# A change to a kernel

A Trainium2 kernel in raw Bass. Each change is traced through the code before it is run; then its result is given, and at the end why.

## The inputs

From the reference program:

~~~python
kernel_name = 'mk_conv_preact_d2_conv_nchw512_r4_0ec2b3'
~~~

The reference program's inputs, by name, type and shape:

~~~text
x: float32 [8, 128, 16, 16]
L0_conv_w_qkv: float32 [384, 128]
L0_conv_w_gate: float32 [4, 128]
L0_conv_b_gate: float32 [4]
L1_conv_W_qkv: float32 [128, 128]
L1_conv_b_qkv: float32 [128]
L1_conv_W_proj: float32 [128, 128]
L1_conv_b_proj: float32 [128]
~~~

## The kernel

This version passes the check below.

~~~python
from contextlib import ExitStack
import concourse.bass as bass
from concourse import mybir
P = 128
B, H, W = 8, 16, 16
N = H * W
DIL = (1, 2, 4, 8)
ND = len(DIL)
CD = P // ND
HEADS = 2
HD = CD // HEADS
KK = 9
PHASES = 2
SLOTS = B // PHASES
QP = N // 4
QR = H // 4
GC = 4
H1 = 4
HD1 = P // H1
PAD = [d if d < 4 else 0 for d in DIL]
ROWS = [H + 2 * p for p in PAD]
EPS = 1e-5
SCALE0 = float(HD) ** -0.5
SCALE1 = float(N) ** -0.5
CENTRE_FIRST = (1, 0, 2)
GB = 2
GROUPS = B // GB
NORM_ON_ACT = (4, 6, 1, 3, 5, 7)
NORM_ON_DVE = (2, 3)
POOL_SUMS = (ND, 2)
RSQRT_AFTER = ((1, 0, 4), (1, 1, 0))
F32 = mybir.dt.float32
BF16 = mybir.dt.bfloat16
ALU = mybir.AluOpType
ACT = mybir.ActivationFunctionType
AX = mybir.AxisListType
W_QKV, W_GATE, W_1T, W_PT, W_B1, W_BP, W_BG, W_END = 0, 384, 388, 516, 644, 645, 646, 650
C_ID, C_GRP, C_RED, C_BLK, C_DIL, C_END = 0, 128, 256, 384, 512, 516
def columns(d, ci):
    co = (ci - 1) * d
    return max(0, -co), min(W, W - co), co
def pieces(s):
    d = DIL[s]
    if PAD[s]:
        return [(3, 0, 1, 0, 0, 0, d, H)]
    return [(1, 1, 0, 0, 0, 0, 0, H), (2, 0, 2, d, -d, 0, d, H - d)]
def row_offsets(s, j):
    if PAD[s]:
        return 0, 3
    return (0 if QR * j >= DIL[s] else 1), (3 if QR * j + DIL[s] < H else 2)
def additions(s):
    pairs = [(3 * ci + 1, 3 * ci + ri) for ci, ri in ((1, 0), (0, 0), (1, 2), (0, 2), (2, 0))]
    pairs += [(4, 1), (7, 8), (4, 7)]
    after = [None, None, 0, 1, None, 3, 4, 6]
    return [(t, a, f) for (t, a), f in zip(pairs, after)]
ADDS = len(additions(0))
ADD_NEEDS = (1, 2, 2, 2, 3, 3, 3, 3)
def valid_rows(s, ri):
    if PAD[s]:
        return 0, H
    ro = (ri - 1) * DIL[s]
    return max(0, -ro), min(H, H - ro)
def view(t, offset, dims, p0=0, parts=P):
    step = t[:].ap[0][0]
    return bass.AP(t, p0 * step + offset, [[step, parts]] + [list(x) for x in dims if x[1] > 1])
def build(nc, x, wpack, consts, selc, out):
    with ExitStack() as ctx:
        def sb(name, shape, dtype=F32):
            return ctx.enter_context(nc.sbuf_tensor(name, shape, dtype))
        def sem(name):
            return ctx.enter_context(nc.semaphore(name))
        xt = sb("xt", [P, B, N])
        xn = sb("xn", [P, B, N])
        wp = sb("wp", [P, W_END])
        cs = sb("cs", [P, C_END])
        sel = sb("sel", [P, 4, ND, P])
        q = sb("q", [P, ND, PHASES, N])
        k = [sb(f"k{s}", [P, PHASES, ROWS[s], W]) for s in range(ND)]
        v = [sb(f"v{s}", [P, PHASES, ROWS[s], W]) for s in range(ND)]
        qk = [sb(f"qk{s}", [P, KK, N]) for s in range(ND)]
        pv = [sb(f"pv{s}", [P, KK, N]) for s in range(ND)]
        acc = sb("acc", [P, PHASES, ND, N])
        shifted = sb("shifted", [P, KK, QP])
        expd = sb("expd", [P, KK, QP])
        prob = sb("prob", [P, PHASES, KK, QP])
        part = [sb(f"part{n}", [P, KK, QP], BF16) for n in range(3)]
        rest = sb("rest", [P, KK, QP])
        sel16 = sb("sel16", [P, 4, ND, P], BF16)
        smax = sb("smax", [P, QP])
        ssum = sb("ssum", [P, QP])
        srec = sb("srec", [P, QP])
        sums = sb("sums", [P, B, 2])
        sums1 = sb("sums1", [P, B, 2])
        gst = sb("gst", [P, B, 2])
        gsq = sb("gsq", [P, B])
        gvar = sb("gvar", [P, B])
        mhalf = sb("mhalf", [P, B])
        rstd = sb("rstd", [P, B])
        nbias = sb("nbias", [P, B])
        warm = sb("warm", [P, 1])
        pooled = sb("pooled", [P, B])
        pexp = sb("pexp", [P, PHASES, P])
        glog = sb("glog", [P, PHASES, ND])
        gsh = sb("gsh", [P, PHASES, ND])
        gex = sb("gex", [P, PHASES, ND])
        gpick = sb("gpick", [P, PHASES, ND])
        gmax = sb("gmax", [P, PHASES])
        minus = sb("minus", [P, 1])
        per_n = sb("per_n", [P, 1])
        signs = sb("signs", [P, 2])
        gtwo = sb("gtwo", [P, PHASES, ND // 2])
        gsum = sb("gsum", [P, PHASES])
        grec = sb("grec", [P, PHASES])
        gsel = sb("gsel", [P, PHASES])
        gate = sb("gate", [P, PHASES])
        x1 = sb("x1", [P, B, N])
        xn1 = sb("xn1", [P, GROUPS, GB, N])
        pT = sb("pT", [P, GROUPS, GB * 2, P])
        amax = sb("amax", [P, GROUPS, GB])
        ash = sb("ash", [P, GROUPS, GB, HD1])
        aex = sb("aex", [P, GROUPS, GB, HD1])
        asum = sb("asum", [P, GROUPS, GB])
        arec = sb("arec", [P, GROUPS, GB])
        ablk = sb("ablk", [P, GROUPS, GB, P])
        mT = sb("mT", [P, GROUPS, GB, P])
        p1 = sb("p1", [P, GROUPS, GB, N])
        ps = ctx.enter_context(nc.psum_tensor("ps", [P, 8, 512], F32))
        SC = (4, 6)
        ST = 7
        PROJ_BANKS = (0, 1, 2, 3, 6)
        IDLE_BANK = 5
        BANK = (4, 6, 0, 2)
        x_loaded = [sem(f"x_loaded{i}") for i in range(4)]
        w_loaded = sem("w_loaded")
        c_loaded = sem("c_loaded")
        grp_loaded = sem("grp_loaded")
        sel_zeroed = sem("sel_zeroed")
        sel_loaded = sem("sel_loaded")
        halo_zeroed = sem("halo_zeroed")
        dve_settled = sem("dve_settled")
        cells_set = sem("cells_set")
        sum_ready = sem("sum_ready")
        square_ready = sem("square_ready")
        gstats_ready = sem("gstats_ready")
        nbias_ready = sem("nbias_ready")
        var_ready = sem("var_ready")
        rstd_ready = sem("rstd_ready")
        pool_settled = sem("pool_settled")
        xn_ready = sem("xn_ready")
        xn_act_ready = sem("xn_act_ready")
        pexp_ready = sem("pexp_ready")
        glog_ready = sem("glog_ready")
        gate_ready = sem("gate_ready")
        gshift_ready = sem("gshift_ready")
        gexp_ready = sem("gexp_ready")
        proj_ready = sem("proj_ready")
        proj_copied = sem("proj_copied")
        qk_ready = sem("qk_ready")
        scores_ready = sem("scores_ready")
        shift_ready = sem("shift_ready")
        exp_ready = sem("exp_ready")
        prob_ready = sem("prob_ready")
        part_ready = [sem(f"part{n}_ready") for n in range(3)]
        rest_ready = sem("rest_ready")
        sel16_ready = sem("sel16_ready")
        spread_ready = sem("spread_ready")
        pv_ready = sem("pv_ready")
        added = sem("added")
        dve_added = sem("dve_added")
        restored = sem("restored")
        xn1_act_ready = sem("xn1_act_ready")
        xn1_ready = sem("xn1_ready")
        pT_ready = sem("pT_ready")
        pT_copied = sem("pT_copied")
        att_ready = sem("att_ready")
        ashift_ready = sem("ashift_ready")
        aexp_ready = sem("aexp_ready")
        ablk_ready = sem("ablk_ready")
        mT_ready = sem("mT_ready")
        mT_copied = sem("mT_copied")
        p1_ready = sem("p1_ready")
        p1_copied = sem("p1_copied")
        fin_ready = sem("fin_ready")
        out_ready = sem("out_ready")
        out_stored = sem("out_stored")
        ident = cs[:, C_ID:C_ID + P]
        def group(g):
            first = PHASES * GB * (g % 2) + g // 2
            return slice(first, first + PHASES * (GB - 1) + 1, PHASES)
        def batch(g, i):
            return group(g).start + PHASES * i
        tiles = []
        for ph in range(PHASES):
            tiles += [(kind, s, ph) for s in range(ND) for kind in (0, 1)] + [(2, s, ph) for s in range(ND)]
        def of_phase(ph):
            return slice(ph, B, PHASES)
        def operands(ph, s, n, target, slot):
            ci, ri = divmod(slot, 3)
            c0, c1, _ = columns(DIL[s], ci)
            r0, r1 = valid_rows(s, ri)
            def rect(t):
                return t.rearrange("p (r c) -> p r c", c=W)[:, r0:r1, c0:c1]
            o = rect(acc[:, ph, s, :] if target == 4 else pv[s][:, target, :])
            a = rect(pv[s][:, 4, :]) if n == 0 and PAD[s] else o
            return o, a, rect(pv[s][:, slot, :])
        block = ctx.enter_context(nc.Block())
        @block.sync
        def _(sp):
            xv = x.rearrange("b c n -> c b n")
            for i in range(4):
                first = B // 2 * (i % 2) + i // 2
                bs = slice(first, first + PHASES + 1, PHASES)
                sp.dma_start(xt[:, bs, :], xv[:, bs, :]).then_inc(x_loaded[i], 16)
            sp.dma_start(wp[:], wpack).then_inc(w_loaded, 16)
            sp.wait_ge(sel_zeroed, 1)
            for j in range(4):
                sp.dma_start(sel[32 * j:32 * j + 32, j, :, :], selc).then_inc(sel_loaded, 16)
            for n in range(B):
                b = batch(n // GB, n % GB)
                sp.wait_ge(out_ready, n + 1)
                sp.dma_start(out[b], x1[:, b, :]).then_inc(out_stored, 16)
            sp.wait_ge(out_stored, 16 * B)
        @block.gpsimd
        def _(pool):
            for cell, value in ((mhalf, -0.5), (minus, -1.0), (per_n, 1.0 / N)):
                nc.gpsimd.memset(cell[:], value).then_inc(cells_set, 1)
            nc.gpsimd.memset(sel[:], 0.0).then_inc(sel_zeroed, 1)
            for s in range(ND):
                if PAD[s]:
                    for t in (k[s], v[s]):
                        for r in (0, PAD[s] + H):
                            last = nc.gpsimd.memset(t[:, :, r:r + PAD[s], :], 0.0)
            last.then_inc(halo_zeroed, 1)
            pool_done = [0]
            def link(ins):
                pool_done[0] += 1
                ins.then_inc(pool_settled, 1)
                pool.wait_ge(pool_settled, pool_done[0])
            pool.wait_ge(cells_set, 3)
            def rsqrt(n, bs):
                pool.wait_ge(var_ready, n + 1)
                nc.gpsimd.tensor_tensor(rstd[:, bs], gvar[:, bs], mhalf[:, bs], ALU.pow).then_inc(rstd_ready, 1)
            for ph in range(PHASES):
                rsqrt(ph, of_phase(ph))
            pool.wait_ge(nbias_ready, PHASES)
            link(nc.gpsimd.tensor_tensor(pooled[:], sums[:, :, 0], view(per_n, 0, [[0, B]]), ALU.mult))
            link(nc.gpsimd.tensor_tensor(pooled[:], pooled[:], rstd[:], ALU.mult))
            link(nc.gpsimd.tensor_tensor(pooled[:], pooled[:], nbias[:], ALU.add))
            for ph in range(PHASES):
                dst = pexp[:, ph, :].rearrange("p (i j h) -> p i j h", j=SLOTS, h=HEADS)
                nc.gpsimd.tensor_copy(dst, view(pooled, ph, [[0, P // (SLOTS * HEADS)], [PHASES, SLOTS], [0, HEADS]])
                                      ).then_inc(pexp_ready, 1)
            pool.wait_ge(gexp_ready, 1)
            pool.wait_ge(c_loaded, 32)
            nc.gpsimd.tensor_tensor(gpick[:], gex[:], view(cs, C_DIL, [[0, PHASES], [1, ND]]), ALU.mult)
            link(nc.gpsimd.tensor_tensor(gtwo[:], gex[:, :, 0:2], gex[:, :, 2:4], ALU.add))
            link(nc.gpsimd.tensor_tensor(gsum[:], gtwo[:, :, 0], gtwo[:, :, 1], ALU.add))
            link(nc.gpsimd.tensor_tensor(grec[:], gsum[:], view(minus, 0, [[0, PHASES]]), ALU.pow))
            link(nc.gpsimd.tensor_tensor(gpick[:, :, 0:2], gpick[:, :, 0:2], gpick[:, :, 2:4], ALU.add))
            link(nc.gpsimd.tensor_tensor(gsel[:], gpick[:, :, 0], gpick[:, :, 1], ALU.add))
            nc.gpsimd.tensor_tensor(gate[:], gsel[:], grec[:], ALU.mult).then_inc(gate_ready, 1)
            base = 0
            for ph in range(PHASES):
                for s in range(POOL_SUMS[ph]):
                    for n, (target, slot, after) in enumerate(additions(s)):
                        chunk = 12 * ph + 3 * s + ADD_NEEDS[n]
                        if n == 0 or ADD_NEEDS[n] > ADD_NEEDS[n - 1]:
                            pool.wait_ge(pv_ready, chunk)
                        if after is not None:
                            pool.wait_ge(added, base + after + 1)
                        o, a, b = operands(ph, s, n, target, slot)
                        nc.gpsimd.tensor_tensor(o, a, b, ALU.add).then_inc(added, 1)
                        if (ph, s, n) in RSQRT_AFTER:
                            g = RSQRT_AFTER.index((ph, s, n))
                            rsqrt(PHASES + g, group(g))
                    base += ADDS
            for g in range(len(RSQRT_AFTER), GROUPS):
                rsqrt(PHASES + g, group(g))
        @block.scalar
        def _(act):
            act.dma_start(cs[:, C_GRP:C_GRP + P], consts[:, C_GRP:C_GRP + P]).then_inc(grp_loaded, 16)
            act.wait_ge(cells_set, 1)
            nc.scalar.activation(warm[:], mhalf[:, 0:1], ACT.Exp)
            def square_sum(n):
                ph, j = divmod(n, SLOTS)
                b = PHASES * j + ph
                act.wait_ge(x_loaded[n // 2], 16)
                nc.scalar.activation(xn1[:, b // GB, b % GB, :], xt[:, b, :], ACT.Square,
                                     accum_out=sums[:, b, 1:2]).then_inc(square_ready, 1)
            def load_consts():
                act.dma_start(cs[:, C_ID:C_ID + P], consts[:, C_ID:C_ID + P]).then_inc(c_loaded, 16)
                act.dma_start(cs[:, C_RED:C_END], consts[:, C_RED:C_END]).then_inc(c_loaded, 16)
            def first_norm(b):
                act.wait_ge(nbias_ready, b % PHASES + 1)
                nc.scalar.activation(xn[:, b, :], xt[:, b, :], ACT.Identity, bias=nbias[:, b:b + 1],
                                     scale=rstd[:, b:b + 1]).then_inc(xn_act_ready, 1)
            def copy_tile(n):
                kind, s, ph = tiles[n]
                if n == 0:
                    act.wait_ge(halo_zeroed, 1)
                act.wait_ge(proj_ready, n + 1)
                src = ps[:, PROJ_BANKS[n % len(PROJ_BANKS)], 0:N]
                if kind == 0:
                    nc.scalar.copy(q[:, s, ph, :], src).then_inc(proj_copied, 1)
                else:
                    dst = (k, v)[kind - 1][s][:, ph, PAD[s]:PAD[s] + H, :]
                    nc.scalar.copy(dst, src.rearrange("p (r c) -> p r c", c=W)).then_inc(proj_copied, 1)
            def gate_exp():
                act.wait_ge(gshift_ready, 1)
                nc.scalar.activation(gex[:], gsh[:], ACT.Exp).then_inc(gexp_ready, 1)
            def softmax_exp(ph):
                act.wait_ge(shift_ready, ph + 1)
                if ph:
                    act.wait_ge(prob_ready, ph)
                nc.scalar.activation(expd[:], shifted[:], ACT.Exp, scale=SCALE0).then_inc(exp_ready, 1)
            def copy_selection(s):
                act.wait_ge(sel_loaded, 64)
                nc.scalar.copy(sel16[:, :, s, :], sel[:, :, s, :]).then_inc(sel16_ready, 1)
            def first_part():
                act.wait_ge(prob_ready, PHASES)
                nc.scalar.copy(part[0][:], prob[:, PHASES - 1]).then_inc(part_ready[0], 1)
            def second_part():
                act.wait_ge(rest_ready, 1)
                nc.scalar.copy(part[1][:], rest[:]).then_inc(part_ready[1], 1)
            def squares(g):
                for i in range(GB):
                    b = batch(g, i)
                    act.wait_ge(sum_ready, B + GB * g + i + 1)
                    nc.scalar.activation(pT[:, g, 2 * i:2 * i + 2, :].rearrange("p t n -> p (t n)"), x1[:, b, :],
                                         ACT.Square, accum_out=sums1[:, b, 1:2]).then_inc(square_ready, 1)
            def norm(g, i):
                act.wait_ge(nbias_ready, PHASES + g + 1)
                b = batch(g, i)
                nc.scalar.activation(xn1[:, g, i, :], x1[:, b, :], ACT.Identity, bias=nbias[:, b:b + 1],
                                     scale=rstd[:, b:b + 1]).then_inc(xn1_act_ready, 1)
            def copy_projection(g, i):
                act.wait_ge(p1_ready, GB * g + i + 1)
                nc.scalar.activation(p1[:, g, i, :], ps[:, BANK[g] + i, 0:N], ACT.Identity,
                                     bias=wp[:, W_B1:W_B1 + 1]).then_inc(p1_copied, 1)
            def copy_pT(g, i):
                act.wait_ge(pT_ready, GB * g + i + 1)
                nc.scalar.copy(pT[:, g, 2 * i:2 * i + 2, :].rearrange("p a n -> p (a n)"),
                               ps[:, BANK[g] + i, 0:N]).then_inc(pT_copied, 1)
            def attention_exp(g):
                act.wait_ge(ashift_ready, g + 1)
                nc.scalar.activation(aex[:, g], ash[:, g], ACT.Exp, scale=SCALE1).then_inc(aexp_ready, 1)
            def copy_fused(g, i):
                act.wait_ge(mT_ready, GB * g + i + 1)
                nc.scalar.copy(mT[:, g, i, :], ps[:, BANK[g] + i, 0:P]).then_inc(mT_copied, 1)
            for n in range(8):
                square_sum(n)
            first_norm(4)
            first_norm(6)
            for n in range(4):
                copy_tile(n)
            first_norm(1)
            first_norm(3)
            copy_tile(4)
            load_consts()
            copy_tile(5)
            copy_tile(6)
            first_norm(5)
            first_norm(7)
            for n in range(7, 11):
                copy_tile(n)
            gate_exp()
            for n in range(11, 18):
                copy_tile(n)
            softmax_exp(0)
            for n in range(18, 24):
                copy_tile(n)
            softmax_exp(1)
            for n in range(1, 4):
                copy_selection(n)
            first_part()
            second_part()
            squares(0)
            squares(1)
            for i in range(2):
                norm(0, i)
            for i in range(2):
                norm(1, i)
            for i in range(2):
                copy_projection(0, i)
            copy_projection(1, 0)
            for i in range(2):
                copy_pT(0, i)
            copy_projection(1, 1)
            for i in range(2):
                copy_pT(1, i)
            attention_exp(0)
            squares(2)
            attention_exp(1)
            copy_fused(0, 0)
            squares(3)
            copy_fused(0, 1)
            copy_fused(1, 0)
            for i in range(2):
                copy_projection(2, i)
            copy_fused(1, 1)
            for i in range(2):
                copy_pT(2, i)
            for i in range(2):
                copy_projection(3, i)
            attention_exp(2)
            for i in range(2):
                copy_pT(3, i)
            copy_fused(2, 0)
            attention_exp(3)
            copy_fused(2, 1)
            for i in range(2):
                copy_fused(3, i)
        @block.vector
        def _(dve):
            settled = [0]
            def link(ins):
                settled[0] += 1
                ins.then_inc(dve_settled, 1)
                dve.wait_ge(dve_settled, settled[0])
            link(nc.vector.memset(signs[:, 0:1], -1.0))
            link(nc.vector.memset(signs[:, 1:2], 1.0))
            t = qk[0][:].rearrange("p (a i) (r c) -> p a (i r) c", i=3, c=W)
            nc.vector.memset(t[:, 0, :, 0:DIL[0]], 0.0)
            link(nc.vector.memset(t[:, 2, :, W - DIL[0]:W], 0.0))
            def norm_variance(n, bs, bank):
                dve.wait_ge(gstats_ready, n + 1)
                count = len(range(B)[bs])
                link(nc.vector.tensor_tensor(gst[:, bs, :], ps[:, bank, 0:2 * count].rearrange("p (b t) -> p b t", t=2),
                                             view(signs, 0, [[0, count], [1, 2]]), ALU.mult))
                link(nc.vector.tensor_tensor(gsq[:, bs], gst[:, bs, 0], gst[:, bs, 0], ALU.mult))
                nc.vector.scalar_tensor_tensor(out=gvar[:, bs], in0=gst[:, bs, 1], scalar=EPS, in1=gsq[:, bs],
                                               op0=ALU.add, op1=ALU.subtract).then_inc(var_ready, 1)
            def norm_bias(n, bs):
                dve.wait_ge(rstd_ready, n + 1)
                nc.vector.tensor_tensor(nbias[:, bs], gst[:, bs, 0], rstd[:, bs], ALU.mult).then_inc(nbias_ready, 1)
            def first_variance(ph):
                norm_variance(ph, of_phase(ph), ST)
            def first_norm_bias(ph):
                norm_bias(ph, of_phase(ph))
            def second_variance(g):
                norm_variance(PHASES + g, group(g), BANK[g])
            def second_norm_bias(g):
                norm_bias(PHASES + g, group(g))
            def channel_sum(n):
                ph, j = divmod(n, SLOTS)
                b = PHASES * j + ph
                dve.wait_ge(x_loaded[n // 2], 16)
                nc.vector.tensor_reduce(sums[:, b, 0:1], xt[:, b, :], AX.X, ALU.add).then_inc(sum_ready, 1)
            def first_norm(b):
                dve.wait_ge(nbias_ready, b % PHASES + 1)
                nc.vector.tensor_scalar(xn[:, b, :], xt[:, b, :], rstd[:, b:b + 1], nbias[:, b:b + 1],
                                        ALU.mult, ALU.add).then_inc(xn_ready, 1)
            def gate_shift():
                dve.wait_ge(glog_ready, 1)
                link(nc.vector.tensor_tensor(glog[:], ps[:, ST, 32:32 + PHASES * ND].rearrange("p (h s) -> p h s", s=ND),
                                             view(wp, W_BG, [[0, PHASES], [1, ND]]), ALU.add))
                link(nc.vector.tensor_reduce(gmax[:], glog[:], AX.X, ALU.max))
                nc.vector.tensor_tensor(gsh[:], glog[:], view(gmax, 0, [[1, PHASES], [0, ND]]),
                                        ALU.subtract).then_inc(gshift_ready, 1)
            def multiply_qk(ph, s, ci):
                if ci == 0:
                    dve.wait_ge(proj_copied, tiles.index((1, s, ph)) + 1)
                if ph and ci == 0:
                    dve.wait_ge(scores_ready, s + 1)
                c0, c1, co = columns(DIL[s], ci)
                for n, ri, dri, r0, dr, a0, da, rows in pieces(s):
                    o = view(qk[s], (3 * ci + ri) * N + r0 * W + c0, [[dri * N + dr * W, n], [W, rows], [1, c1 - c0]])
                    a = view(q, (s * PHASES + ph) * N + r0 * W + c0, [[dr * W, n], [W, rows], [1, c1 - c0]])
                    b = view(k[s], (ph * ROWS[s] + a0) * W + c0 + co, [[da * W, n], [W, rows], [1, c1 - c0]])
                    last = nc.vector.tensor_tensor(o, a, b, ALU.mult)
                if ci == 2:
                    last.then_inc(qk_ready, 1)
            def softmax_shift(ph):
                dve.wait_ge(scores_ready, ND * (ph + 1))
                link(nc.vector.tensor_reduce(smax[:], view(ps, 512 * SC[ph], [[1, QP], [256, 3], [QP, 3]]), AX.XY, ALU.max))
                if ph:
                    dve.wait_ge(exp_ready, ph)
                nc.vector.tensor_tensor(shifted[:].rearrange("p (c r) n -> p c r n", r=3),
                                        view(ps, 512 * SC[ph], [[256, 3], [QP, 3], [1, QP]]),
                                        view(smax, 0, [[0, 3], [0, 3], [1, QP]]), ALU.subtract).then_inc(shift_ready, 1)
            def softmax_divide(ph):
                dve.wait_ge(exp_ready, ph + 1)
                link(nc.vector.tensor_reduce(ssum[:], view(expd, 0, [[1, QP], [QP, KK]]), AX.X, ALU.add))
                link(nc.vector.reciprocal(srec[:], ssum[:]))
                dve.wait_ge(gate_ready, 1)
                nc.vector.scalar_tensor_tensor(out=prob[:, ph, :, :], in0=expd[:], scalar=gate[:, ph:ph + 1],
                                               in1=view(srec, 0, [[0, KK], [1, QP]]), op0=ALU.mult, op1=ALU.mult
                                               ).then_inc(prob_ready, 1)
            def split_rest():
                dve.wait_ge(part_ready[0], 1)
                nc.vector.tensor_tensor(rest[:], prob[:, PHASES - 1], part[0][:], ALU.subtract).then_inc(rest_ready, 1)
            def third_part():
                dve.wait_ge(part_ready[1], 1)
                nc.vector.tensor_tensor(part[2][:], rest[:], part[1][:], ALU.subtract).then_inc(part_ready[2], 1)
            def multiply_pv(ph, s, chunk):
                ci = CENTRE_FIRST[chunk]
                c = 12 * ph + 3 * s + chunk
                if chunk == 0:
                    dve.wait_ge(proj_copied, tiles.index((2, s, ph)) + 1)
                dve.wait_ge(spread_ready, c + 1)
                if ph and chunk == 0:
                    dve.wait_ge(added, ADDS * (s + 1))
                c0, c1, co = columns(DIL[s], ci)
                nc_ = c1 - c0
                for n, ri, dri, r0, dr, a0, da, rows in pieces(s):
                    o = view(pv[s], (3 * ci + ri) * N + r0 * W + c0, [[dri * N + dr * W, n], [W, rows], [1, nc_]])
                    if ci == 1 and n == 1:
                        o = view(acc, (ph * ND + s) * N, [[W, rows], [1, nc_]])
                    a = view(ps, 1024 * (c % 2) + 64 * r0 + W * ri + c0, [[W * dri + 64 * dr, n], [64, rows], [1, nc_]])
                    b = view(v[s], (ph * ROWS[s] + a0) * W + c0 + co, [[da * W, n], [W, rows], [1, nc_]])
                    last = nc.vector.tensor_tensor(o, a, b, ALU.mult)
                last.then_inc(pv_ready, 1)
            def add_neighbours(ph, s):
                done = ADDS * (s - POOL_SUMS[ph])
                for n, (target, slot, after) in enumerate(additions(s)):
                    if n == 0 or ADD_NEEDS[n] > ADD_NEEDS[n - 1]:
                        dve.wait_ge(pv_ready, 12 * ph + 3 * s + ADD_NEEDS[n])
                    if after is not None:
                        dve.wait_ge(dve_added, done + after + 1)
                    o, a, b = operands(ph, s, n, target, slot)
                    nc.vector.tensor_tensor(o, a, b, ALU.add).then_inc(dve_added, 1)
            def first_residual(g):
                for i in range(GB):
                    dve.wait_ge(restored, GB * g + i + 1)
                    b = batch(g, i)
                    nc.vector.scalar_tensor_tensor(out=x1[:, b, :], in0=ps[:, BANK[g] + i, 0:N], scalar=1.0,
                                                   in1=xt[:, b, :], op0=ALU.mult, op1=ALU.add,
                                                   accum_out=sums1[:, b, 0:1]).then_inc(sum_ready, 1)
            def attention_shift(g):
                dve.wait_ge(att_ready, g + 1)
                att = ps[:, BANK[g]:BANK[g] + GB, 0:HD1]
                link(nc.vector.tensor_reduce(amax[:, g], att, AX.X, ALU.max))
                nc.vector.tensor_tensor(ash[:, g], att, view(amax, GB * g, [[1, GB], [0, HD1]]),
                                        ALU.subtract).then_inc(ashift_ready, 1)
            def attention_divide(g):
                dve.wait_ge(aexp_ready, g + 1)
                link(nc.vector.tensor_reduce(asum[:, g], aex[:, g], AX.X, ALU.add))
                link(nc.vector.reciprocal(arec[:, g], asum[:, g]))
                for i in range(GB):
                    nc.vector.scalar_tensor_tensor(out=ablk[:, g, i, :].rearrange("p (h e) -> p h e", h=H1),
                                                   in0=view(aex, (GB * g + i) * HD1, [[0, H1], [1, HD1]]),
                                                   scalar=arec[:, g, i:i + 1], in1=view(cs, C_BLK, [[HD1, H1], [1, HD1]]),
                                                   op0=ALU.mult, op1=ALU.mult).then_inc(ablk_ready, 1)
            def second_residual(g, i):
                dve.wait_ge(fin_ready, GB * g + i + 1)
                b = batch(g, i)
                nc.vector.scalar_tensor_tensor(out=x1[:, b, :], in0=ps[:, BANK[g] + i, 0:N],
                                               scalar=wp[:, W_BP:W_BP + 1], in1=x1[:, b, :], op0=ALU.add,
                                               op1=ALU.add).then_inc(out_ready, 1)
            def norm(g, i):
                b = batch(g, i)
                dve.wait_ge(nbias_ready, PHASES + g + 1)
                nc.vector.tensor_scalar(xn1[:, g, i, :], x1[:, b, :], rstd[:, b:b + 1], nbias[:, b:b + 1],
                                        ALU.mult, ALU.add).then_inc(xn1_ready, 1)
            for n in range(5):
                channel_sum(n)
            first_variance(0)
            for n in range(5, 8):
                channel_sum(n)
            first_norm_bias(0)
            first_norm(0)
            first_norm(2)
            first_variance(1)
            first_norm_bias(1)
            for i in range(3):
                multiply_qk(0, 0, i)
            for i in range(3):
                multiply_qk(0, 1, i)
            for i in range(2):
                multiply_qk(0, 2, i)
            gate_shift()
            multiply_qk(0, 2, 2)
            for i in range(3):
                multiply_qk(0, 3, i)
            for i in range(2):
                multiply_qk(1, 0, i)
            softmax_shift(0)
            multiply_qk(1, 0, 2)
            multiply_qk(1, 1, 0)
            softmax_divide(0)
            for i in range(1, 3):
                multiply_qk(1, 1, i)
            multiply_qk(1, 2, 0)
            for i in range(3):
                multiply_pv(0, 0, i)
            for i in range(1, 3):
                multiply_qk(1, 2, i)
            for i in range(2):
                multiply_pv(0, 1, i)
            for i in range(3):
                multiply_qk(1, 3, i)
            multiply_pv(0, 1, 2)
            for i in range(3):
                multiply_pv(0, 2, i)
            softmax_shift(1)
            for i in range(2):
                multiply_pv(0, 3, i)
            softmax_divide(1)
            multiply_pv(0, 3, 2)
            split_rest()
            for i in range(2):
                multiply_pv(1, 0, i)
            third_part()
            first_residual(0)
            multiply_pv(1, 0, 2)
            multiply_pv(1, 1, 0)
            second_variance(0)
            first_residual(1)
            for i in range(1, 3):
                multiply_pv(1, 1, i)
            second_variance(1)
            for i in range(2):
                multiply_pv(1, 2, i)
            second_norm_bias(0)
            second_norm_bias(1)
            multiply_pv(1, 2, 2)
            multiply_pv(1, 3, 0)
            add_neighbours(1, 2)
            for i in range(1, 3):
                multiply_pv(1, 3, i)
            add_neighbours(1, 3)
            attention_shift(0)
            attention_shift(1)
            first_residual(2)
            attention_divide(0)
            first_residual(3)
            second_variance(2)
            attention_divide(1)
            second_norm_bias(2)
            second_variance(3)
            for i in range(2):
                norm(2, i)
            second_norm_bias(3)
            for i in range(2):
                norm(3, i)
            for i in range(2):
                second_residual(0, i)
            attention_shift(2)
            attention_divide(2)
            attention_shift(3)
            second_residual(1, 0)
            attention_divide(3)
            second_residual(1, 1)
            for i in range(2):
                second_residual(2, i)
            for i in range(2):
                second_residual(3, i)
        @block.tensor
        def _(pe):
            def mm(o, w, m, start=True, stop=True):
                return nc.tensor.matmul(o, w, m, start=start, stop=stop)
            def keep_clock(n, shifted=0):
                if shifted:
                    pe.wait_ge(shift_ready, shifted)
                for _ in range(n):
                    mm(ps[:, IDLE_BANK, 0:P], xt[:, 0, 0:P], xt[:, 0, 0:P])
            def first_stats(ph):
                if ph == 0:
                    pe.wait_ge(grp_loaded, 16)
                else:
                    pe.wait_ge(var_ready, ph)
                pe.wait_ge(sum_ready, SLOTS * (ph + 1))
                pe.wait_ge(square_ready, SLOTS * (ph + 1))
                mm(ps[:, ST, 0:2 * SLOTS].rearrange("p (j t) -> p j t", t=2), cs[:, C_GRP:C_GRP + P],
                   sums[:, of_phase(ph), :]).then_inc(gstats_ready, 1)
            def project(n):
                kind, s, ph = tiles[n]
                if n == 0:
                    pe.wait_ge(w_loaded, 16)
                bank = PROJ_BANKS[n % len(PROJ_BANKS)]
                if n >= len(PROJ_BANKS):
                    pe.wait_ge(proj_copied, n - len(PROJ_BANKS) + 1)
                w0 = W_QKV + P * kind + CD * s
                for j in range(SLOTS):
                    b = PHASES * j + ph
                    if n % (3 * ND) == 0:
                        every = [PHASES * i + h for h in range(PHASES) for i in range(SLOTS)]
                        same = [x for x in every if (x in NORM_ON_ACT) == (b in NORM_ON_ACT)]
                        pe.wait_ge(xn_act_ready if b in NORM_ON_ACT else xn_ready, same.index(b) + 1)
                    last = mm(ps[32 * j:32 * j + 32, bank, 0:N], wp[:, w0:w0 + CD], xn[:, b, :])
                last.then_inc(proj_ready, 1)
            def gate_logits():
                pe.wait_ge(pexp_ready, PHASES)
                pe.wait_ge(var_ready, PHASES)
                for ph in range(PHASES):
                    last = mm(ps[:, ST, 32 + ND * ph:32 + ND * ph + ND], pexp[:, ph, :], wp[:, W_GATE:W_GATE + ND])
                last.then_inc(glog_ready, 1)
            def sum_scores(ph, s):
                if s == 0 and ph:
                    pe.wait_ge(proj_copied, len(tiles))
                    pe.wait_ge(gshift_ready, 1)
                if s == 0 and ph == 0:
                    pe.wait_ge(c_loaded, 32)
                pe.wait_ge(qk_ready, ND * ph + s + 1)
                w = cs[:, C_RED + 32 * s:C_RED + 32 * s + 32]
                for ci, n in ((0, 2), (2, 1)) if s == 0 else ((0, 1), (1, 1), (2, 1)):
                    c0, c1, _ = columns(DIL[s], ci) if s else (0, W, 0)
                    for j in range(4):
                        i0, i1 = row_offsets(s, j)
                        def dims(offset, slot):
                            if s == 0:
                                return [[offset, n], [slot, 3], [1, QP]]
                            return [[slot, i1 - i0], [W, QR], [1, c1 - c0]]
                        o = view(ps, 512 * SC[ph] + 256 * ci + QP * i0 + c0, dims(256, QP), 32 * j, 32)
                        m = view(qk[s], (3 * ci + i0) * N + QP * j + c0, dims(3 * N, N))
                        last = mm(o, w, m, start=(s == 0), stop=(s == ND - 1 and ci > 0))
                last.then_inc(scores_ready, 1)
            def spread(ph, s, chunk):
                ci = CENTRE_FIRST[chunk]
                c = 12 * ph + 3 * s + chunk
                if c % 12 == 0:
                    pe.wait_ge(prob_ready, ph + 1)
                if c == 0:
                    pe.wait_ge(sel_loaded, 64)
                    pe.wait_ge(proj_copied, len(tiles))
                if c >= 2:
                    pe.wait_ge(pv_ready, c - 1)
                split = ph == PHASES - 1 and s > 0
                if split and s == 1 and chunk == 0:
                    pe.wait_ge(sel16_ready, ND - 1)
                    for n in range(3):
                        pe.wait_ge(part_ready[n], 1)
                c0, c1, _ = columns(DIL[s], ci)
                for j in range(4):
                    i0, i1 = row_offsets(s, j)
                    dims = lambda slot, row: [[slot, i1 - i0], [row, QR], [1, c1 - c0]]
                    o = view(ps, 1024 * (c % 2) + 64 * QR * j + W * i0 + c0, dims(W, 64))
                    for n in range(3 if split else 1):
                        if split:
                            w, m = sel16, view(part[n], (3 * ci + i0) * QP + c0, dims(QP, W))
                        else:
                            w, m = sel, view(prob, (ph * KK + 3 * ci + i0) * QP + c0, dims(QP, W))
                        last = mm(o, w[:, j, s, :], m, start=(n == 0), stop=(n == 2 or not split))
                last.then_inc(spread_ready, 1)
            def restore(g):
                ph, first = g // 2, GB * (g % 2)
                if g % 2 == 0:
                    pe.wait_ge(added, ADDS * sum(POOL_SUMS[:ph + 1]))
                    if POOL_SUMS[ph] < ND:
                        pe.wait_ge(dve_added, ADDS * (ND - POOL_SUMS[ph]))
                if ph == 0:
                    pe.wait_ge(shift_ready, g + 1)
                if g == 2:
                    pe.wait_ge(pv_ready, 12 * PHASES)
                for i in range(GB):
                    for s in range(ND):
                        last = mm(ps[32 * s:32 * s + 32, BANK[g] + i, 0:N],
                                  ident[:, 32 * (first + i):32 * (first + i) + 32], acc[:, ph, s, :])
                    last.then_inc(restored, 1)
            def group_stats(g):
                pe.wait_ge(sum_ready, B + GB * (g + 1))
                pe.wait_ge(square_ready, B + GB * (g + 1))
                mm(ps[:, BANK[g], 0:2 * GB].rearrange("p (i t) -> p i t", t=2), cs[:, C_GRP:C_GRP + P],
                   sums1[:, group(g), :]).then_inc(gstats_ready, 1)
            def project_second(g, i):
                if g in NORM_ON_DVE:
                    pe.wait_ge(xn1_ready, GB * (g - NORM_ON_DVE[0]) + i + 1)
                else:
                    pe.wait_ge(xn1_act_ready, GB * g + i + 1)
                mm(ps[:, BANK[g] + i, 0:N], wp[:, W_1T:W_1T + P], xn1[:, g, i, :]).then_inc(p1_ready, 1)
            def transpose(g, i):
                pe.wait_ge(p1_copied, GB * g + i + 1)
                for t in range(2):
                    last = nc.tensor.transpose(ps[:, BANK[g] + i, P * t:P * t + P],
                                               p1[:, g, i, P * t:P * t + P], ident)
                last.then_inc(pT_ready, 1)
            def attention(g):
                for i in range(GB):
                    pe.wait_ge(pT_copied, GB * g + i + 1)
                    for t in range(2):
                        for h in range(H1):
                            w = pT[:, g, 2 * i + t, HD1 * h:HD1 * h + HD1]
                            last = mm(ps[32 * h:32 * h + 32, BANK[g] + i, 0:HD1], w, w,
                                      start=(t == 0), stop=(t == 1))
                last.then_inc(att_ready, 1)
            def fuse(g, i):
                pe.wait_ge(ablk_ready, GB * g + i + 1)
                mm(ps[:, BANK[g] + i, 0:P], ablk[:, g, i, :], wp[:, W_PT:W_PT + P]).then_inc(mT_ready, 1)
            def finish(g, i):
                pe.wait_ge(mT_copied, GB * g + i + 1)
                mm(ps[:, BANK[g] + i, 0:N], mT[:, g, i, :], p1[:, g, i, :]).then_inc(fin_ready, 1)
            pe.wait_ge(x_loaded[0], 16)
            keep_clock(4)
            first_stats(0)
            keep_clock(5)
            first_stats(1)
            for n in range(11):
                project(n)
            gate_logits()
            sum_scores(0, 0)
            project(11)
            project(12)
            sum_scores(0, 1)
            project(13)
            project(14)
            for i in range(2, 4):
                sum_scores(0, i)
            for n in range(15, 24):
                project(n)
            sum_scores(1, 0)
            for i in range(3):
                spread(0, 0, i)
            for i in range(2):
                spread(0, 1, i)
            sum_scores(1, 1)
            spread(0, 1, 2)
            spread(0, 2, 0)
            sum_scores(1, 2)
            for i in range(1, 3):
                spread(0, 2, i)
            sum_scores(1, 3)
            for i in range(3):
                spread(0, 3, i)
            keep_clock(2, 1)
            keep_clock(3, 1)
            for i in range(2):
                spread(1, 0, i)
            restore(0)
            spread(1, 0, 2)
            spread(1, 1, 0)
            group_stats(0)
            restore(1)
            for i in range(1, 3):
                spread(1, 1, i)
            group_stats(1)
            for i in range(3):
                spread(1, 2, i)
            spread(1, 3, 0)
            for i in range(2):
                project_second(0, i)
            for i in range(2):
                project_second(1, i)
            for i in range(2):
                transpose(0, i)
            for i in range(1, 3):
                spread(1, 3, i)
            transpose(1, 0)
            attention(0)
            transpose(1, 1)
            attention(1)
            restore(2)
            restore(3)
            fuse(0, 0)
            group_stats(2)
            finish(0, 0)
            group_stats(3)
            fuse(0, 1)
            for i in range(2):
                fuse(1, i)
            finish(0, 1)
            for i in range(2):
                project_second(2, i)
            project_second(3, 0)
            for i in range(2):
                transpose(2, i)
            project_second(3, 1)
            attention(2)
            for i in range(2):
                transpose(3, i)
            finish(1, 0)
            attention(3)
            for i in range(2):
                fuse(2, i)
            finish(1, 1)
            for i in range(2):
                finish(2, i)
            for i in range(2):
                fuse(3, i)
            for i in range(2):
                finish(3, i)
def kernel(**inputs):
    import numpy as np
    import concourse.bacc as bacc
    from concourse.bass_utils import run_bass_kernel_spmd
    def get(name):
        return np.asarray(inputs[name])
    wpack = np.concatenate([
        get("L0_conv_w_qkv").T, get("L0_conv_w_gate").T, get("L1_conv_W_qkv").T, get("L1_conv_W_proj").T,
        get("L1_conv_b_qkv")[:, None], get("L1_conv_b_proj")[:, None],
        np.broadcast_to(get("L0_conv_b_gate"), (P, ND))], axis=1)
    p = np.arange(P)
    score = np.arange(32)
    head_of = 2 * (p // CD) + p % CD // HD
    reduce_ = np.zeros((P, ND, 32), np.float32)
    for s in range(ND):
        reduce_[p, s, 8 * s + head_of] = 1
    consts = np.concatenate([
        np.eye(P, dtype=np.float32), (p[:, None] // GC == p // GC).astype(np.float32) / (GC * N), reduce_.reshape(P, -1),
        (p[:, None] // HD1 == p // HD1).astype(np.float32),
        (p[:, None] % 32 // 8 == np.arange(ND)).astype(np.float32)], axis=1)
    selc = np.zeros((32, ND, P), np.float32)
    for s in range(ND):
        selc[:, s, :] = score[:, None] == 8 * s + head_of
    arrays = {"x_dram": np.ascontiguousarray(get("x").reshape(B, P, N)),
              "wpack_dram": np.ascontiguousarray(wpack), "consts_dram": np.ascontiguousarray(consts),
              "selc_dram": selc}
    nc = bacc.Bacc("TRN2", target_bir_lowering=False, num_devices=1)
    args = [nc.dram_tensor(n, a.shape, mybir.dt.from_np(a.dtype), kind="ExternalInput").ap() for n, a in arrays.items()]
    out = nc.dram_tensor("out_dram", (B, P, N), F32, kind="ExternalOutput").ap()
    build(nc, *args, out)
    r = run_bass_kernel_spmd(nc, [arrays], core_ids=[0])
    return r.results[0]["out_dram"].reshape(B, P, H, W)
~~~

## The check

Each version is built for the chip and then run in the instruction-level simulator with its race detector on. The run must end, and the outputs must be finite and agree with the reference within bounds. A version can fail by a data race, a semaphore race, a deadlock, NaN or inf, wrong values, a read of memory that it has not written, or a refusal by the build. The simulator fills memory that was never written with NaN and refuses most reads of bytes that still belong to an earlier tile.

## Change 1, to the kernel above

~~~diff
--- before.py
+++ after.py
@@ -30,7 +30,6 @@
 POOL_SUMS = (ND, 2)
 RSQRT_AFTER = ((1, 0, 4), (1, 1, 0))
 F32 = mybir.dt.float32
-BF16 = mybir.dt.bfloat16
 ALU = mybir.AluOpType
 ACT = mybir.ActivationFunctionType
 AX = mybir.AxisListType
@@ -73,7 +72,7 @@
         xn = sb("xn", [P, B, N])
         wp = sb("wp", [P, W_END])
         cs = sb("cs", [P, C_END])
-        sel = sb("sel", [P, 4, ND, P])
+        sel = sb("sel", [P, ND, P])
         q = sb("q", [P, ND, PHASES, N])
         k = [sb(f"k{s}", [P, PHASES, ROWS[s], W]) for s in range(ND)]
         v = [sb(f"v{s}", [P, PHASES, ROWS[s], W]) for s in range(ND)]
@@ -83,9 +82,6 @@
         shifted = sb("shifted", [P, KK, QP])
         expd = sb("expd", [P, KK, QP])
         prob = sb("prob", [P, PHASES, KK, QP])
-        part = [sb(f"part{n}", [P, KK, QP], BF16) for n in range(3)]
-        rest = sb("rest", [P, KK, QP])
-        sel16 = sb("sel16", [P, 4, ND, P], BF16)
         smax = sb("smax", [P, QP])
         ssum = sb("ssum", [P, QP])
         srec = sb("srec", [P, QP])
@@ -134,7 +130,6 @@
         w_loaded = sem("w_loaded")
         c_loaded = sem("c_loaded")
         grp_loaded = sem("grp_loaded")
-        sel_zeroed = sem("sel_zeroed")
         sel_loaded = sem("sel_loaded")
         halo_zeroed = sem("halo_zeroed")
         dve_settled = sem("dve_settled")
@@ -160,9 +155,6 @@
         shift_ready = sem("shift_ready")
         exp_ready = sem("exp_ready")
         prob_ready = sem("prob_ready")
-        part_ready = [sem(f"part{n}_ready") for n in range(3)]
-        rest_ready = sem("rest_ready")
-        sel16_ready = sem("sel16_ready")
         spread_ready = sem("spread_ready")
         pv_ready = sem("pv_ready")
         added = sem("added")
@@ -212,9 +204,8 @@
                 bs = slice(first, first + PHASES + 1, PHASES)
                 sp.dma_start(xt[:, bs, :], xv[:, bs, :]).then_inc(x_loaded[i], 16)
             sp.dma_start(wp[:], wpack).then_inc(w_loaded, 16)
-            sp.wait_ge(sel_zeroed, 1)
             for j in range(4):
-                sp.dma_start(sel[32 * j:32 * j + 32, j, :, :], selc).then_inc(sel_loaded, 16)
+                sp.dma_start(sel[32 * j:32 * j + 32, :, :], selc).then_inc(sel_loaded, 16)
             for n in range(B):
                 b = batch(n // GB, n % GB)
                 sp.wait_ge(out_ready, n + 1)
@@ -224,7 +215,6 @@
         def _(pool):
             for cell, value in ((mhalf, -0.5), (minus, -1.0), (per_n, 1.0 / N)):
                 nc.gpsimd.memset(cell[:], value).then_inc(cells_set, 1)
-            nc.gpsimd.memset(sel[:], 0.0).then_inc(sel_zeroed, 1)
             for s in range(ND):
                 if PAD[s]:
                     for t in (k[s], v[s]):
@@ -313,15 +303,6 @@
                 if ph:
                     act.wait_ge(prob_ready, ph)
                 nc.scalar.activation(expd[:], shifted[:], ACT.Exp, scale=SCALE0).then_inc(exp_ready, 1)
-            def copy_selection(s):
-                act.wait_ge(sel_loaded, 64)
-                nc.scalar.copy(sel16[:, :, s, :], sel[:, :, s, :]).then_inc(sel16_ready, 1)
-            def first_part():
-                act.wait_ge(prob_ready, PHASES)
-                nc.scalar.copy(part[0][:], prob[:, PHASES - 1]).then_inc(part_ready[0], 1)
-            def second_part():
-                act.wait_ge(rest_ready, 1)
-                nc.scalar.copy(part[1][:], rest[:]).then_inc(part_ready[1], 1)
             def squares(g):
                 for i in range(GB):
                     b = batch(g, i)
@@ -370,10 +351,6 @@
             for n in range(18, 24):
                 copy_tile(n)
             softmax_exp(1)
-            for n in range(1, 4):
-                copy_selection(n)
-            first_part()
-            second_part()
             squares(0)
             squares(1)
             for i in range(2):
@@ -486,12 +463,6 @@
                 nc.vector.scalar_tensor_tensor(out=prob[:, ph, :, :], in0=expd[:], scalar=gate[:, ph:ph + 1],
                                                in1=view(srec, 0, [[0, KK], [1, QP]]), op0=ALU.mult, op1=ALU.mult
                                                ).then_inc(prob_ready, 1)
-            def split_rest():
-                dve.wait_ge(part_ready[0], 1)
-                nc.vector.tensor_tensor(rest[:], prob[:, PHASES - 1], part[0][:], ALU.subtract).then_inc(rest_ready, 1)
-            def third_part():
-                dve.wait_ge(part_ready[1], 1)
-                nc.vector.tensor_tensor(part[2][:], rest[:], part[1][:], ALU.subtract).then_inc(part_ready[2], 1)
             def multiply_pv(ph, s, chunk):
                 ci = CENTRE_FIRST[chunk]
                 c = 12 * ph + 3 * s + chunk
@@ -506,7 +477,7 @@
                     o = view(pv[s], (3 * ci + ri) * N + r0 * W + c0, [[dri * N + dr * W, n], [W, rows], [1, nc_]])
                     if ci == 1 and n == 1:
                         o = view(acc, (ph * ND + s) * N, [[W, rows], [1, nc_]])
-                    a = view(ps, 1024 * (c % 2) + 64 * r0 + W * ri + c0, [[W * dri + 64 * dr, n], [64, rows], [1, nc_]])
+                    a = view(ps, 64 * (c % 2) + 128 * r0 + W * ri + c0, [[W * dri + 128 * dr, n], [128, rows], [1, nc_]])
                     b = view(v[s], (ph * ROWS[s] + a0) * W + c0 + co, [[da * W, n], [W, rows], [1, nc_]])
                     last = nc.vector.tensor_tensor(o, a, b, ALU.mult)
                 last.then_inc(pv_ready, 1)
@@ -597,10 +568,8 @@
                 multiply_pv(0, 3, i)
             softmax_divide(1)
             multiply_pv(0, 3, 2)
-            split_rest()
             for i in range(2):
                 multiply_pv(1, 0, i)
-            third_part()
             first_residual(0)
             multiply_pv(1, 0, 2)
             multiply_pv(1, 1, 0)
@@ -715,22 +684,13 @@
                     pe.wait_ge(proj_copied, len(tiles))
                 if c >= 2:
                     pe.wait_ge(pv_ready, c - 1)
-                split = ph == PHASES - 1 and s > 0
-                if split and s == 1 and chunk == 0:
-                    pe.wait_ge(sel16_ready, ND - 1)
-                    for n in range(3):
-                        pe.wait_ge(part_ready[n], 1)
                 c0, c1, _ = columns(DIL[s], ci)
                 for j in range(4):
                     i0, i1 = row_offsets(s, j)
                     dims = lambda slot, row: [[slot, i1 - i0], [row, QR], [1, c1 - c0]]
-                    o = view(ps, 1024 * (c % 2) + 64 * QR * j + W * i0 + c0, dims(W, 64))
-                    for n in range(3 if split else 1):
-                        if split:
-                            w, m = sel16, view(part[n], (3 * ci + i0) * QP + c0, dims(QP, W))
-                        else:
-                            w, m = sel, view(prob, (ph * KK + 3 * ci + i0) * QP + c0, dims(QP, W))
-                        last = mm(o, w[:, j, s, :], m, start=(n == 0), stop=(n == 2 or not split))
+                    o = view(ps, 512 * j + 64 * (c % 2) + W * i0 + c0, dims(W, 128))
+                    m = view(prob, (ph * KK + 3 * ci + i0) * QP + c0, dims(QP, W), 32 * j, 32)
+                    last = mm(o, sel[32 * j:32 * j + 32, s, :], m)
                 last.then_inc(spread_ready, 1)
             def restore(g):
                 ph, first = g // 2, GB * (g % 2)
~~~

### Trace

1. The diff, hunk by hunk.
- `BF16` goes. `sel` shrinks from `[P, 4, ND, P]` to `[P, ND, P]`. `part`, `rest` and `sel16` go.
- Semaphores `sel_zeroed`, `part_ready`, `rest_ready` and `sel16_ready` go.
- SP: the wait on `sel_zeroed` goes; four DMAs write `sel[32*j:32*j+32, :, :]`, each adding 16 to `sel_loaded`.
- Pool: the memset of `sel` goes.
- ACT: `copy_selection`, `first_part`, `second_part` and their calls go.
- DVE: `split_rest` and `third_part` go; the PSUM read `a` in `multiply_pv` gets a new layout.
- PE `spread`: the split path goes. The output becomes `512 * j + 64 * (c % 2) + W * i0 + c0` with row step 128. The operands become 32-partition slices at `32 * j`.

2. `sel` coverage. The DMAs for j = 0..3 write partitions 0-31, 32-63, 64-95 and 96-127, each a full `[32, ND, P]` block equal to the shape of `selc`. Every byte is written, so the memset is not needed. The reader waits with `pe.wait_ge(sel_loaded, 64)` at c = 0, the full 4 × 16. `halo_zeroed` still rides on the last halo memset. No removed name is left in use.

3. Operand legality. `sel[32j:32j+32, s, :]` is the stationary operand, K = 32 and M = 128. The moving operand, `view(prob, ..., 32 * j, 32)`, starts at the same partition. The Trainium skill, "TensorE: Matmul & The Clock Gate", states that the row tile position follows the start partitions of both operands at 0/32/64/96, which these match. The four matmuls are four row tiles, writing banks 0, 1, 2 and 3, one bank each. The largest offset inside a bank is 64 + 16·2 + 128·3 + 15 = 495 < 512, so each output stays in one bank. The old weights were zero outside block j, so contracting over those 32 partitions alone gives the same sum.

4. Address agreement. The writer puts image row r = 4j + rr, slot i, column x at 512j + 128·rr + 64·(c%2) + 16i + x, which is 128r + 64·(c%2) + 16i + x. The reader uses `64 * (c % 2) + 128 * r0 + W * ri + c0` with `[128, rows]`: the same formula. For s = 2 (d = 4), the piece `(2, 0, 2, 4, -4, 0, 4, 12)` starts at row 4, slot 0, and steps 32 − 512 to row 0, slot 2. Slot 0 covers rows 4-15 and slot 2 covers rows 0-11. `row_offsets` writes slot 0 for j ≥ 1 and slot 2 for j ≤ 2, which matches. The layout is right in bytes.

5. Banks per chunk. Before, chunk c used offsets 1024·(c%2) + 0..1023: even chunks banks 0-1, odd chunks banks 2-3. After, every chunk uses banks 0-3 on all 128 partitions, and parity only picks columns 0-47 or 64-111 of each 128-column row. Is the write of chunk c still kept apart from the read of chunk c − 1?

6. The waits, run by hand. `spread` has `if c >= 2: pe.wait_ge(pv_ready, c - 1)`, and `multiply_pv` has `dve.wait_ge(spread_ready, c + 1)` and `last.then_inc(pv_ready, 1)`.
- c = 0: PE waits on `prob_ready` ≥ 1, `sel_loaded` ≥ 64 and `proj_copied` ≥ 24, writes columns 0-47 of banks 0-3, and raises `spread_ready` to 1.
- c = 1: `c % 12 == 0`, `c == 0` and `c >= 2` are all false, so `spread(0, 0, 1)` has no wait and writes columns from 64 in banks 0-3.
- DVE `multiply_pv(0, 0, 0)` waits on `proj_copied` ≥ 9 and `spread_ready` ≥ 1, then reads 16 rows at step 128, that is banks 0-3. Nothing makes it wait for `spread_ready` ≥ 2, and nothing makes chunk 1 wait for `pv_ready` ≥ 1.
- c = 2: waits `pv_ready` ≥ 1, so it follows the read of chunk 0, but not the read of chunk 1.
- c = 12: waits `prob_ready` ≥ 2 and `pv_ready` ≥ 11. `softmax_divide(1)` stands before `multiply_pv(0, 3, 2)` on DVE, so the read of chunk 11 is still unordered with it.
- c = 23: waits `pv_ready` ≥ 22, which covers chunk 21; the read of chunk 22 is free to overlap.

7. What such an overlap means. The Trainium skill, "PSUM — Partial Sum Buffer", states that a TensorE write and a VectorE read on the same bank × quadrant collide even at disjoint columns, that the hardware does not arbitrate, and that PSUM is to be guarded by bank × quadrant rather than by address. Chunk 1's write and chunk 0's read share banks 0-3 and all four quadrants with no semaphore between them. This is an unordered pair of accesses to one bank, and it repeats for each neighbouring pair of chunks.

8. Written-bits. Each spread matmul has `start=True, stop=True` and overwrites. The start of chunk c clears the bits of its bank, not the data, so the other parity's columns keep their values.

9. Other users of banks 0-3. Projections use banks 0, 1, 2, 3, 6, and chunk 0 waits on `proj_copied` ≥ 24, so all copies are done. Chunk 1 follows chunk 0 on PE. `restore(2)` waits on `pv_ready` ≥ 24 before writing banks 0-1, and `restore(3)` comes after it for banks 2-3. Chunks 22 and 23 are issued before both. The scores sit in banks 4-5 and 6-7, outside the new range.

10. Removed waits. PE loses its waits on `sel16_ready` and `part_ready`; `prob[:, 1]` is still covered by `pe.wait_ge(prob_ready, ph + 1)` at c = 12. ACT loses waits on `sel_loaded` ≥ 64, `prob_ready` ≥ 2 and `rest_ready`; the next block, `squares(0)`, waits on `sum_ready` ≥ 9, raised by `first_residual(0)`. DVE loses waits on `part_ready`, which guarded only removed buffers. No surviving wait counts a removed increment, so no wait becomes unreachable.

11. Weighing. Shapes, operand partitions, addresses and semaphore totals close in steps 2-4 and 8-10, so a build refusal, a deadlock or an unwritten read is not indicated. The one fault is step 6: the double buffer, formerly split by bank pair, now shares banks 0-3, while the wait `pv_ready >= c - 1` still lets a write and a read be in flight together. The ordering is missing on every schedule, first between `spread(0, 0, 1)` and `multiply_pv(0, 0, 0)`. Wrong values could only follow from that collision. The forecast is a data race, in the form of a PSUM bank conflict.

Verdict before the run: it fails with a data race (chance of passing: 7 in 100).

### Result

The version failed with a data race.

~~~text
PsumBankConflict: PSUM bank conflict (core 0): DVE READ(ps) and the earlier PE WRITE(ps) both use PSUM bank 0, partitions 0-31, and nothing orders them: the earlier instruction is PE instruction #166 and engine DVE is only synchronized with PE instructions through #165.
Prior Instruction I-951 :  PE Matmult out=[dt.float32@ps_set+65:[[4096, 128], [16, 3], [128, 4], [1, 15]]] in=[dt.float32@prob_set+1:[[1152, 32], [16, 12], [1, 15]], dt.float32@sel_set:[[512, 32], [1, 128]]] start_tensor_calc=True stop_tensor_calc=True tile_size=(32, 128) tile_position=(0, 0) 
Current Instruction I-494 : DVE TensorTensor wait:S[spread_ready]>=1 out=[dt.float32@pv0_set+768:[[2304, 128], [1, 768]]] in=[dt.float32@ps_set:[[4096, 128], [16, 3], [128, 16], [1, 16]], dt.float32@v0_set:[[576, 128], [16, 3], [1, 256]]] op=AluOpType.mult  update:S[pv_ready]++1
~~~

## Trying a fix

Step 6 found this fault: PE #166 is `spread(0, 0, 1)` at `ps` +65, and DVE I-494 is `multiply_pv(0, 0, 0)`, synchronized only through #165. With every chunk now in banks 0-3, chunk c must wait for chunk c - 1's read; banks 4-7 offer no free second set.

~~~diff
--- before.py
+++ after.py
@@ -683,6 +683,6 @@
                     pe.wait_ge(sel_loaded, 64)
                     pe.wait_ge(proj_copied, len(tiles))
-                if c >= 2:
-                    pe.wait_ge(pv_ready, c - 1)
+                if c >= 1:
+                    pe.wait_ge(pv_ready, c)
                 c0, c1, _ = columns(DIL[s], ci)
                 for j in range(4):
~~~

Each spread now follows the previous chunk's read, and `spread_ready` already orders its own read, so banks 0-3 have one user at a time. The new risk is a deadlock, since both engine programs interleave other work. Following them through chunk 23, including `restore(0)` after chunk 13 and the score sums, every awaited product stands early enough on DVE. Passing is very likely, with a hidden second conflict the remaining doubt. Chance of passing: 92 in 100.

The patched version passed the check.

The run confirms that the cure holds in the simulator: no conflict, no deadlock, values within bounds; the patched version was not run on a chip. In this four-bank layout the wait adds no needless order, but it gives up the overlap of chunk c's write with chunk c - 1's read. The term `64 * (c % 2)` in `o` and `a` now protects nothing and could go from both.

## Why change 1 failed

The rule comes from the Trainium skill, "PSUM — Partial Sum Buffer": a TensorE write and a VectorE read on one bank × quadrant collide even at disjoint columns. Before the change, `1024 * (c % 2)` kept even chunks in banks 0-1 and odd chunks in banks 2-3, so `c - 1` was enough. By the same page, an overlap on a chip raises `PSUM_COLLISION` and can return wrong reads (not run).

The trace in hindsight. Steps 5 to 7 decided it: apart from one number in step 6 they hold, and the patched version passed once the wait they question was tightened.

Step 6 has one false number: chunk 1 "writes columns from 64". With `ci` = 0 and d = 1, `c0` = 1, so its first column is 65. The bank is unchanged.

The failing run had stopped at the conflict. The patched version leaves the operands and addresses of steps 3 and 4 as they were, and its pass bears out both the build and the values.

To carry over. When a change re-lays a PSUM double buffer that TensorE fills while VectorE reads, compute the banks each half occupies. If the halves share a bank × quadrant, a wait that allows one chunk of overlap no longer keeps the engines apart, however disjoint the columns are.
